# A change to a kernel

A Trainium2 kernel in raw Bass. Each change is traced through the code before it is run; then its result is given, and at the end why.

## The inputs

The reference program's inputs, by name, type and shape:

~~~text
x: float32 [4, 512, 512]
ctx_2048: float32 [4, 512, 512]
mask_BxS2_bk0: bool [4, 512]
L0_attn_q_w: float32 [512, 512]
L0_attn_q_b: float32 [512]
L0_attn_kv_w: float32 [1024, 512]
L0_attn_kv_b: float32 [1024]
L0_attn_o_w: float32 [512, 512]
L0_xattn_gamma: float32 []
L0_ffn_w_gate: float32 [2048, 512]
L0_ffn_w_up: float32 [2048, 512]
L0_ffn_w_down: float32 [512, 2048]
L1_attn_Wqkv: float32 [512, 1536]
L1_attn_bqkv: float32 [1536]
L1_attn_Wo: float32 [512, 512]
L1_attn_bo: float32 [512]
L1_ffn_gate_up_packed: int32 [2816, 64]
L1_ffn_gate_up_scales: float16 [4, 2816]
L1_ffn_down_packed: int32 [512, 176]
L1_ffn_down_scales: float16 [11, 512]
~~~

## The kernel

This version passes the check below. Parts that the changes do not touch are left out, as marked.

~~~python
from contextlib import ExitStack
import concourse.bass as bass
import numpy as np
from concourse import mybir
F32 = mybir.dt.float32
F32R = mybir.dt.float32r
BF16 = mybir.dt.bfloat16
F16 = mybir.dt.float16
I32 = mybir.dt.int32
U32 = mybir.dt.uint32
U8 = mybir.dt.uint8
U16 = mybir.dt.uint16
# ... lines 13 to 15 left out
P = 128
B, S, D = 4, 512, 512
NT = S // P
NF = D // P
LOWEST = -3.0e38
LN_EPS = 1e-5
ROUND = 1.5 * 2.0 ** 23
# ... lines 23 to 26 left out
    def sbuf(self, name, shape, dt=F32, side="left"):
        return self.tiles.enter_context(self.nc.sbuf_tensor(f"{self.stage}_{name}", shape, dt, side=side))
    def sem(self, name):
        self.sems.append(self.names.enter_context(self.nc.semaphore(f"{self.stage}_{name}")))
        return self.sems[-1]
# ... lines 32 to 38 left out
        for sem in self.sems:
# ... lines 40 to 47 left out
def transpose_tiles(pe, bank, source, ident, tiles=4):
    for k in range(tiles):
        last = pe.transpose(bank[:, k * P:(k + 1) * P], source[:, k, :], ident)
    return last
def split_matmuls(pe, bank, lhs, rhs, tiles, before=None):
# ... lines 53 to 56 left out
        last = pe.matmul(bank, lhs(a, k), rhs(c, k), start=n == 0, stop=n == len(steps) - 1)
# ... lines 58 to 60 left out
    for sem, value in waits:
# ... lines 62 to 64 left out
def wait_tile(eng, sem, b, t, per=1, k=None):
# ... lines 66 to 77 left out
        self.X, self.stats, self.mean_var = X, tiles.stats, tiles.mean_var
# ... lines 79 to 101 left out
        self.X, self.stats, self.mean_var = X, tiles.stats, tiles.mean_var
# ... lines 103 to 138 left out
        act.activation(self.tile(b, t), self.tile(b, t), ACT.Identity, bias=self.var[:, i:i + 1],
                       scale=self.rstd[:, i:i + 1]).then_inc(self.normed, 1)
# ... lines 141 to 149 left out
def rope_attention(nc, block, names, pairs, x_in, xT_in, qk_wT, v_w, o_wT, qk_bias, qk_bias_turned, v_bias, cos, sin, X, norm_tiles, banks, ident):
    NQ = 2 * NF
    with ExitStack() as ctx:
        m = Memory(nc, ctx, names, "rope")
        wT = m.sbuf("wT", [P, 2, NF, 2, D], F32R)
        xt = m.sbuf("xt", [P, NF, S])
        fold = m.sbuf("fold", [P, 2, NF, D], F32R)
        bias = m.sbuf("bias", [P, NQ])
        bias_turned = m.sbuf("bias_turned", [P, NQ])
        v_column = m.sbuf("v_column", [P, NF])
# ... lines 160 to 169 left out
        neg = m.sbuf("neg", [P, NT])
        total = m.sbuf("total", [P, NT])
        inverse = m.sbuf("inverse", [P, NT])
# ... lines 173 to 188 left out
        consts, v_loaded, o_loaded = (m.sem(n) for n in ("consts", "v_loaded", "o_loaded"))
# ... lines 190 to 198 left out
        v_ready, v_biased, v_high, v_low = (m.sem(n) for n in ("v_ready", "v_biased", "v_high", "v_low"))
        scores_ready, neg_ready, probs_ready, p_turned, p_high, p_low = (
            m.sem(n) for n in ("scores_ready", "neg_ready", "probs_ready", "p_turned", "p_high", "p_low"))
        out_ready, inverted = m.sem("out_ready"), m.sem("inverted")
# ... lines 203 to 321 left out
        def _(dve):
# ... lines 323 to 332 left out
            def rotate(b, o):
# ... lines 334 to 339 left out
                for half in range(2):
                    to = slice(64 * half, 64 * half + 64)
                    at = slice(64 - 64 * half, 128 - 64 * half)
# ... lines 343 to 468 left out
class TernaryWeights:
# ... lines 470 to 476 left out
        self.first = m.sbuf("first", [P, self.CHUNK], BF16, side="right")
# ... lines 478 to 483 left out
        self.ones_set, self.summed, self.totals, self.spread, self.measured, self.rated, self.clipped, self.kept = (
            m.sem(n) for n in ("ones_set", "summed", "totals", "spread", "measured", "rated", "clipped", "kept"))
# ... lines 486 to 501 left out
    def total(self, dve, of, n):
# ... lines 503 to 509 left out
    def shifted(self, n):
# ... lines 511 to 517 left out
    def shift_by_act(self, act, n):
        act.wait_ge(self.rated, n // 8 + 1)
        act.activation(self.chunks[n], self.chunks[n], ACT.Copy, scale=self.rate[:, n // 4:n // 4 + 1],
                       bias=ROUND).then_inc(self.shifted_by_act, 1)
# ... lines 522 to 535 left out
class HeadPairs:
# ... lines 537 to 539 left out
        self.ctx_in, self.X = ctx_in, X
# ... lines 541 to 550 left out
    def load(self, sp, g):
        b, pair = divmod(g, NT)
        for half in range(2):
            for h in range(2):
                to, at = slice(64 * half, 64 * half + 64), slice(64 * h, 64 * h + 64)
# ... lines 556 to 576 left out
def head_attention(nc, block, names, past, pairs, start, ctxT_in, gamma_in, w_ternary, weights, X, norm_tiles, banks, ident):
    DH, NH = 64, 2
# ... lines 579 to 582 left out
    BY_ACT = (1, 3, 4, 6, 7)
# ... lines 584 to 589 left out
    with ExitStack() as ctx:
# ... lines 591 to 596 left out
        neg = m.sbuf("neg", [P, 2, TILES])
        total = m.sbuf("total", [P, 2, TILES])
        inverse = m.sbuf("inverse", [P, 2, TILES])
        spread = m.sbuf("spread", [P, 2, D])
# ... lines 601 to 607 left out
        scores_ready, neg_ready, probs_ready, p_turned, kept_by_act, kept_by_dve = (
            m.sem(n) for n in ("scores_ready", "neg_ready", "probs_ready", "p_turned", "kept_by_act", "kept_by_dve"))
        inverted, o_ready, spread_ready, spread_kept, scaled = (
            m.sem(n) for n in ("inverted", "o_ready", "spread_ready", "spread_kept", "scaled"))
# ... lines 612 to 752 left out
        def _(pe):
            for n in range(ALL + TILES):
# ... lines 755 to 780 left out
                if g >= 1 and k in (4, 6):
# ... lines 782 to 789 left out
                    for f in (f0, f0 + 1):
                        for hh in range(NH):
                            at = slice(DH * hh, DH * hh + DH)
                            last = pe.matmul(banks[5 + j % 2][at, :], cT[:, b % 2, f, pair * P + DH * hh:pair * P + DH * hh + DH],
                                             pT[:, j % 2, hh, f], start=f == 0, stop=f == NF - 1)
                    if f0 == 2:
                        last.then_inc(o_ready, 1)
                        pe.wait_ge(gamma_ready, 1)
                        pe.wait_ge(inverted, j + 1)
                        if j >= 1:
                            pe.wait_ge(spread_kept, j)
                        if g == MEANS:
                            pe.wait_ge(weights.measured, 1)
                        for qq in range(NF):
                            for hh in range(NH):
                                at = slice(DH * hh, DH * hh + DH)
                                one = inverse[:, j % 2, hh * NF + qq:hh * NF + qq + 1].to_broadcast([P, DH])
                                last = pe.matmul(banks[7][at, qq * P:(qq + 1) * P], one, gamma_eye[:], start=True, stop=True)
                        last.then_inc(spread_ready, 1)
            start.turn_q(pe, 0)
        return Past(norm, names, m.sems)
class TernaryStart:
# ... lines 812 to 818 left out
        self.weights, self.hadamard, self.X, self.banks, self.ident = weights, hadamard, X, banks, ident
# ... lines 820 to 835 left out
    def quantized(self, dve, t):
        i = slice(t % NT, t % NT + 1)
        x = self.X[:, t // NT, t % NT, :]
        if t == 0:
            dve.tensor_copy(self.eye16[:], self.ident).then_inc(self.eye_ready, 1)
# ... lines 841 to 844 left out
        dve.reciprocal(self.rate[:, i], self.step_x[:, i]).then_inc(self.rated, 1)
# ... lines 846 to 851 left out
        dve.tensor_scalar(self.q[:, t % 2], self.q32[:], ROUND + self.QB - 1, ROUND, ALU.min,
                          ALU.subtract).then_inc(self.q_ready, 1)
# ... lines 854 to 860 left out
    def keep_q(self, act, t, bank=None):
        act.wait_ge(self.q_turned, t + 1)
        source = (self.banks[5][:] if bank is None else bank).bitcast(BF16)
        act.activation(self.qT[:, t % 2].rearrange("p f n -> p (f n)"), source[:, 0:D], ACT.Copy).then_inc(self.qT_ready, 1)
class CausalStart:
    DH, GH = 32, 4
# ... lines 867 to 871 left out
    def __init__(self, nc, names, begin, top, gpsimd_copies, wqkv, qk_bias, X, banks, ident):
        m = self.m = Memory(nc, None, names, "causal_start")
        self.nc, self.begin, self.end, self.top, self.bottom = nc, begin, begin, top, top
        self.wqkv, self.qk_bias, self.X, self.banks, self.ident = wqkv, qk_bias, X, banks, ident
        GH = self.GH
        self.wH, self.wL = self.right("wH", [P, NF, 3 * D]), self.right("wL", [P, NF, 3 * D])
        self.raw = nc.alloc_sbuf_tensor_at("causal_raw", [P, NF, 3 * D], F32, offset=self.bottom)
        self.xT = self.right("xT", [P, 2, NF, S])
        self.qk = self.left("qk", [P, 2, 2, S], F32R)
# ... lines 881 to 890 stand in the diff
        self.bias_loaded, self.warmed, self.masks, self.scaled_bias = (
            m.sem(n) for n in ("bias_loaded", "warmed", "masks", "scaled_bias"))
# ... lines 893 to 895 left out
    def left(self, name, shape, dt=F32):
        size = -(-int(np.prod(shape[1:])) * 4 // 32) * 32
        self.end += size
        return self.nc.alloc_sbuf_tensor_at(f"causal_{name}", shape, dt, offset=self.end - size)
# ... lines 900 to 911 left out
    def load_bias(self, sp):
        sp.dma_start(self.bias[:], self.qk_bias).then_inc(self.bias_loaded, 16)
# ... lines 914 to 918 left out
    def q_lows(self, dve, n):
        w, c = self.PIECES[n]
        dve.wait_ge(self.w_high, n + 1)
        dve.scalar_tensor_tensor(out=self.piece(self.wL, w, c), in0=self.piece(self.raw, w, c), scalar=self.SCALE,
                                 in1=self.piece(self.wH, w, c).bitcast(F32), op0=ALU.mult, op1=ALU.subtract).then_inc(self.q_low, 1)
    def kv_lows(self, pool, n):
        w, c = self.PIECES[n]
        pool.wait_ge(self.w_high, n + 1)
        pool.tensor_tensor(self.piece(self.wL, w, c), self.piece(self.raw, w, c),
                           self.piece(self.wH, w, c).bitcast(F32), ALU.subtract).then_inc(self.kv_low, 1)
# ... lines 929 to 933 left out
    def warm(self, act):
        act.wait_ge(self.bias_loaded, 16)
        act.activation(self.extra[:, 0:1], self.bias[:, 0:1], ACT.Exp).then_inc(self.warmed, 1)
    def scale_bias(self, dve):
        dve.wait_ge(self.warmed, 1)
        dve.tensor_scalar(self.bias[:, 0:NF], self.bias[:, 0:NF], self.SCALE, None, ALU.mult).then_inc(self.scaled_bias, 1)
    def turn_x(self, pe, f):
        transpose_tiles(pe, self.banks[f], self.X[:, 0][:, :, f * P:(f + 1) * P], self.ident).then_inc(self.x_turned, 1)
    def x_highs(self, act, f):
        act.wait_ge(self.x_turned, f + 1)
        act.activation(self.xT[:, 0, f], self.banks[f][:], ACT.Copy).then_inc(self.x_high, 1)
    def x_lows(self, dve, f):
        dve.wait_ge(self.x_high, f + 1)
        dve.tensor_tensor(self.xT[:, 1, f], self.banks[f][:], self.xT[:, 0, f].bitcast(F32), ALU.subtract).then_inc(self.x_low, 1)
    def project(self, pe, j):
        self.wait_split(pe, j, 0)
        pe.wait_ge(self.x_low, NF)
        w, at = (self.wH, self.wL), slice(j * D, j * D + P)
        split_matmuls(pe, self.banks[j][:], lambda a, k: w[a][:, k, at], lambda c, k: self.xT[:, c, k], NF).then_inc(self.qk_ready, 1)
    def column(self, G, j):
        return self.bias[:, j * NF + G % NF:j * NF + G % NF + 1]
    def high(self, act, G, j, bank):
# ... lines 956 to 958 left out
        if G:
            for copies in self.stacked[j]:
                act.wait_ge(copies, 16 * 3 * self.GH // 2 * G)
        act.activation(self.qk[:, j, 0], bank[:], ACT.Identity, bias=self.column(G, j)).then_inc(self.qk_high, 1)
    def low(self, dve, G, j, bank):
        dve.wait_ge(self.qk_high, 2 * G + j + 1)
        dve.scalar_tensor_tensor(out=self.qk[:, j, 1], in0=bank[:], scalar=self.column(G, j),
                                 in1=self.qk[:, j, 0].bitcast(F32), op0=ALU.add, op1=ALU.subtract).then_inc(self.qk_low, 1)
    def stack(self, eng, G, j, by):
        DH, to = self.DH, (self.qS, self.kS)[j]
        eng.wait_ge(self.qk_low, 2 * G + j + 1)
        for c, part in enumerate(self.PARTS[j]):
            for h in (2 * by, 2 * by + 1):
                eng.dma_start(to[DH * c:DH * c + DH, G % 2, h].bitcast(F32),
                              self.qk[DH * h:DH * h + DH, j, part].bitcast(F32)).then_inc(self.stacked[j][by], 16)
# ... lines 974 to 982 left out
def ternary_ffn(nc, block, names, past, start, then, w_ternary, weights, X, norm_tiles, banks, ident):
# ... lines 984 to 990 left out
    with ExitStack() as ctx:
# ... lines 992 to 1328 left out
        def _(pe):
# ... lines 1330 to 1392 left out
            def step(t):
                gate_up(t, 0)
                if t == 2:
                    pe.wait_ge(weights.totals, 2)
                    pe.matmul(banks[4][:, 0:1], weights.ones[:], weights.sums2[:, 2:3], start=True,
                              stop=True).then_inc(weights.spread, 1)
# ... lines 1399 to 1428 left out
            then.project(pe, 1)
            down(LAST - 1)
# ... lines 1431 to 1437 stand in the diff
    MASKED = first.MASKED
    TILE = (3, 3, 3, 3, 2, 2, 2, 2, 1, 1, 0)
    FIRST = (0, 1, 2, 3, 0, 1, 2, 3, 0, 2, 0)
    HEADS = (1, 1, 1, 1, 1, 1, 1, 1, 2, 2, 4)
    UNITS = ((3, 0), (3, 1), (3, 2), (3, 3), (2, 0), (2, 1), (2, 2), (1, 0), (1, 1), (0, 0))
    NU = len(UNITS) + 1
    ROW = (0, 4, 7, 9)
    TURN = (5, 6, 7, 8, 9, 10, 11, 12, 13, 14, 15)
    BY_ACT = (1, 3, 4, 5, 7, 8, 9)
# ... lines 1447 to 1450 left out
    SUMS = 3
    TURN_X = ((5, 7), (6, 6), (8, 6), (9, 7))
    COPIES = 16 * 3 * GH // 2
    LATER = (NT - 1) * GH
    with ExitStack() as ctx:
# ... lines 1456 to 1471 stand in the diff
        flat = pT[:].rearrange("p r h t -> p (r h t)")
        bo = spread[:]
        at_tile = (None, 7 * GH * P, 4 * GH * P, 0)
        def probs_of(i):
            if i == 0:
                return probs_of(2)[:, :, 0:P]
            return probs[:, at_tile[i]:at_tile[i] + (i + 1) * GH * P].rearrange("p (h s) -> p h s", h=GH)
# ... lines 1479 to 1495 stand in the diff
            return 0
        def bank_of(G, j):
            return banks[7 if j and G % NF in (1, 0) else 6]
        def exps_done(n):
            G, k = divmod(n, STEPS)
            return G * NT * GH + sum(HEADS[:k + 1])
        def unit_kept(n):
            G, u = divmod(n, NU)
            first = sum(one in BY_ACT for one in range(u))
# ... lines 1505 to 1513 left out
        def stack(eng, G, j, by):
# ... lines 1515 to 1517 left out
            first.stack(eng, G, j, by)
        @block.sync
        def _(sp):
            stack(sp, 0, 0, 0)
            stack(sp, 0, 1, 0)
# ... lines 1523 to 1529 stand in the diff
                stack(sp, G, 1, 0)
                if G == NF + 5:
                    past.clear(sp, norm.var_ready)
            sp.wait_ge(qk_ready, 2 * GROUPS)
            start.load(sp)
        @block.gpsimd
        def _(pool):
            past.over(pool)
# ... lines 1538 to 1544 stand in the diff
            first.kv_lows(pool, 9)
            stack(pool, 1, 1, 1)
            first.kv_lows(pool, 11)
            for G in range(1, GROUPS + 1):
                b, g = divmod(G, NF)
                if G % NF in (2, 0):
# ... lines 1551 to 1554 left out
                    pool.wait_ge(x_turned, (past_b + 1) * NF)
                    pool.wait_ge(scores_ready, (G - 1) * STEPS + 1)
                    for t in (0, 1) if G % NF else (2, 3):
# ... lines 1558 to 1563 stand in the diff
        @block.scalar
        def _(act):
            past.over(act)
            def x_highs(b, f, bank):
                act.wait_ge(x_turned, b * NF + f + 1)
                act.activation(xT[:, 0, f], banks[bank][:], ACT.Copy).then_inc(x_high, 1)
            def keep(G, u):
                act.wait_ge(p_turned, G * NU + u + 1)
                act.wait_ge(values_done, G)
                i, j = UNITS[u]
                act.activation(pT[:, ROW[j] + i - j].rearrange("p h t -> p (h t)"), banks[3 + (G * NU + u) % 2][:],
                               ACT.Copy).then_inc(kept_by_act, 1)
            def keep_v(b, t):
                act.wait_ge(v_ready, b * NT + t + 1)
                act.wait_ge(values_done, b * NF)
                act.activation(v[:, t], banks[6 + t % 2][:], ACT.Copy).then_inc(v_kept, 1)
            def exps(n):
# ... lines 1581 to 1583 left out
                if i == 0:
                    act.wait_ge(p_turned, G * NU + 5)
                elif G:
                    act.wait_ge(p_turned, (G - 1) * NU + (None, 9, 10, 4)[i])
                for one in range(heads):
                    at = columns.start + one
                    act.activation(probs_of(i)[:, h + one], view[:, one], ACT.Exp, bias=neg[:, G % 2, at:at + 1],
# ... lines 1591 to 1599 stand in the diff
                act.activation(spread[:], banks[7][:], ACT.Copy).then_inc(spread_kept, 1)
            for n in range(GROUPS * STEPS + 10):
                G, k = divmod(n, STEPS)
                b, g = divmod(G, NF)
                for u in BY_ACT:
                    if (k - TURN[u] - 1) % STEPS == 0 and 0 <= (n - TURN[u] - 1) // STEPS < GROUPS:
                        keep((n - TURN[u] - 1) // STEPS, u)
                if G + 1 < GROUPS and k - late(G + 1) in (PROJECT[0][-1] + 1, PROJECT[1][-1] + 1):
                    first.high(act, G + 1, (PROJECT[0][-1] + 1, PROJECT[1][-1] + 1).index(k - late(G + 1)), bank_of(G + 1, (PROJECT[0][-1] + 1, PROJECT[1][-1] + 1).index(k - late(G + 1))))
# ... lines 1609 to 1620 stand in the diff
                if G >= 1 and k == 0:
                    own_weights(G - 1)
        @block.vector
        def _(dve):
            past.over(dve)
            norm.constants(dve)
            def x_lows(b, f, bank):
                dve.wait_ge(x_high, b * NF + f + 1)
                dve.tensor_tensor(xT[:, 1, f], banks[bank][:], xT[:, 0, f].bitcast(F32), ALU.subtract).then_inc(x_low, 1)
            def keep(G, u):
                dve.wait_ge(p_turned, G * NU + u + 1)
                dve.wait_ge(values_done, G)
                i, j = UNITS[u]
                dve.tensor_copy(pT[:, ROW[j] + i - j].rearrange("p h t -> p (h t)"),
                                banks[3 + (G * NU + u) % 2][:]).then_inc(kept_by_dve, 1)
            def tops(n):
# ... lines 1637 to 1640 left out
                if heads == 1:
                    dve.copy_predicated(own_tile[:, 0], mask[:], lowest[:, 0:1].to_broadcast([P, P])).then_inc(masked, 1)
                else:
                    dve.copy_predicated(own_tile, mask[:].unsqueeze(1).to_broadcast([P, heads, P]),
                                        lowest[:, 0:1].unsqueeze(1).to_broadcast([P, heads, P])).then_inc(masked, 1)
                dve.wait_ge(masked, n + 1)
                if i == NT - 1:
                    dve.tensor_reduce(neg[:, G % 2, columns], view, AX, ALU.max, negate=True).then_inc(neg_ready, 1)
                else:
                    dve.tensor_reduce(neg[:, G % 2, columns], view, AX, ALU.max, negate=True).then_inc(tops_ready, 1)
                    dve.wait_ge(tops_ready, G * (STEPS - GH) + k - GH + 1)
                    dve.tensor_scalar(neg[:, G % 2, columns], neg[:, G % 2, columns], -MASKED, None,
                                      ALU.min).then_inc(neg_ready, 1)
            def invert(G):
# ... lines 1655 to 1661 stand in the diff
                old = total[:, G % 2]
# ... lines 1663 to 1678 stand in the diff
                if G >= NF and G % NF == 0:
                    dve.wait_ge(out_ready, G // NF * NT)
                dve.tensor_tensor(oT[:, G % NF], banks[5][:], spread[:], ALU.mult).then_inc(o_scaled, 1)
# ... lines 1682 to 1688 stand in the diff
                dve.tensor_tensor(X[:, b, t, :], banks[OUT[t][1]][:], X[:, b, t, :], ALU.add).then_inc(norm.summed, 1)
            for n in range(GROUPS * STEPS + 11):
                G, k = divmod(n, STEPS)
                b, g = divmod(G, NF)
                for u in (u for u in range(1, NU - 1) if u not in BY_ACT):
# ... lines 1694 to 1709 left out
                    past.norm.scale(dve, 0, B * NT - 4 + n)
                if n == 7:
                    keep_bias()
                if g == 1 and k == SUMS + 1 and G < GROUPS:
                    keep_tails(b)
                for f in range(NF):
                    if b + 1 < B and n - b * NF * STEPS == 2 * STEPS + TURN_X[f][0] + 1:
# ... lines 1717 to 1723 stand in the diff
                    invert(G - 1)
                if 1 <= b < B:
# ... lines 1726 to 1738 left out
        def _(pe):
            w = (wH, wL)
            def turn_x(b, f, bank):
# ... lines 1742 to 1744 left out
                if bank == 7:
                    pe.wait_ge(spread_kept, b * NF - (3 if f == 0 else 2))
                elif f > 1:
                    pe.wait_ge(x_low, b * NF + f)
                transpose_tiles(pe, banks[bank], X[:, b][:, :, f * P:(f + 1) * P], ident).then_inc(x_turned, 1)
            def project(G, j, n):
                at = slice(j * D + G % NF * P, j * D + (G % NF + 1) * P)
                a, c = PASSES[n]
                if n == 0:
                    if G < NF:
                        first.wait_split(pe, j, G)
                    pe.wait_ge(x_high, (G // NF + 1) * NF)
                    pe.wait_ge(x_low, G // NF * NF + 3)
                    if bank_of(G, j) is banks[7]:
                        pe.wait_ge(spread_kept, max(G - 2, 0))
# ... lines 1760 to 1763 left out
                    if G % NF == 2 and j == 0:
                        pe.wait_ge(v_kept, G // NF * NT + 3)
# ... lines 1766 to 1771 left out
            def project_v(b, t):
                if b == 0:
                    first.wait_split(pe, 2, NF - 1)
                if t % 2:
                    pe.wait_ge(spread_kept, b * NF)
                else:
                    pe.wait_ge(qk_low, 2 * (b * NF + 2))
                if t >= 2:
                    pe.wait_ge(v_kept, b * NT + t - 1)
                split_matmuls(pe, banks[6 + t % 2][:], lambda a, k: xT[:, a, k, t * P:(t + 1) * P],
                              lambda a, k: w[a][:, k, 2 * D:3 * D], NF).then_inc(v_ready, 1)
            def sum_values(b):
                pe.wait_ge(v_kept, (b + 1) * NT)
                if b == 0:
                    pe.wait_ge(bias_kept, 1)
                pe.wait_ge(o_scaled, b * NF)
# ... lines 1788 to 1794 stand in the diff
                view, i, h, heads, _ = tile(n)
                if k == 0:
# ... lines 1797 to 1804 left out
            def turn(G, u):
                n = G * NU + u
                i, j = UNITS[u]
                pe.wait_ge(probs_ready, G * NT * GH + GH * (NT - i))
                if n >= 2:
                    pe.wait_ge(*unit_kept(n - 2))
# ... lines 1811 to 1822 stand in the diff
                pe.wait_ge(*unit_kept(G * NU + 8))
# ... lines 1824 to 1830 stand in the diff
                                  pT[:, ROW[j]:ROW[j] + NT - j, h], start=j == 0, stop=False, skip_group_check=True)
                last.then_inc(values_done, 1)
# ... lines 1833 to 1853 stand in the diff
                    if t == 2:
                        pe.wait_ge(v_kept, (b + 2) * NT)
# ... lines 1856 to 1859 left out
                for k in range(NF):
                    last = pe.matmul(banks[bank][:], oT[:, k, t * P:(t + 1) * P], w_o[:, k], start=k == 0, stop=k == NF - 1)
# ... lines 1862 to 1868 stand in the diff
            score(0)
            past.over(pe)
            for n in range(GROUPS * STEPS + 9):
                G, k = divmod(n, STEPS)
                b, g = divmod(G, NF)
                if n + 1 < GROUPS * STEPS:
                    score(n + 1)
                for u in range(NU - 1):
                    if (k - TURN[u]) % STEPS == 0 and 0 <= (n - TURN[u]) // STEPS < GROUPS:
# ... lines 1878 to 1884 stand in the diff
                        tail(G - 1)
                    if k == SPREAD:
                        spread_inverse(G - 1)
                if G + 1 < GROUPS:
# ... lines 1889 to 1909 left out
        return Past(norm, names, m.sems + first.m.sems)
GU = 1408
NI = GU // P
class Fp4Weights:
# ... lines 1914 to 1958 left out
    def unpack(self, act, i):
        act.wait_ge(self.packed, i + 1)
        act.activation(self.values[:, :, i], self.bits[:, i % 2].bitcast(F16), ACT.Copy, scale=self.UNPACK).then_inc(self.unpacked, 1)
    def sort(self, act, b, t, X):
        act.activation(self.x_sorted[:, t].rearrange("p (g n j) -> p g n j", g=self.NG, n=4),
                       X[:, b, t, :].rearrange("p (g j n) -> p g n j", g=self.NG, n=4), ACT.Copy).then_inc(self.sorted_x, 1)
# ... lines 1965 to 1967 left out
        self.ctx_in, self.ctxT_in, self.mask_in, self.X, self.banks, self.ident = ctx_in, ctxT_in, mask_in, X, banks, ident
# ... lines 1969 to 1973 left out
        self.mask = self.place("mask", [P, S], U8)
# ... lines 1975 to 2009 left out
def memory_attention(nc, block, names, past, start, weights, then, fp4_in, X, norm_tiles, banks, ident):
# ... lines 2011 to 2019 left out
    with ExitStack() as stack:
        m = Memory(nc, stack, names, "memory")
        start.room(m)
        raw_turned, raw, mask, drop, xT = start.raw_turned, start.raw, start.mask, start.drop, start.xT
# ... lines 2024 to 2031 left out
        neg = m.sbuf("neg", [P, NT])
        warmed = m.sbuf("warmed", [P, 1])
        total = m.sbuf("total", [P, NT])
        inverse = m.sbuf("inverse", [P, NT])
# ... lines 2036 to 2041 left out
        scores_ready, tops_ready, neg_ready, probs_ready, p_turned, p_high, p_low = (
            m.sem(n) for n in ("scores_ready", "tops_ready", "neg_ready", "probs_ready", "p_turned", "p_high", "p_low"))
        inverted, factors, read = (m.sem(n) for n in ("inverted", "factors", "read"))
# ... lines 2045 to 2303 left out
        self.weights, self.d_packed, self.d_scales, self.banks, self.ident = weights, d_packed, d_scales, banks, ident
# ... lines 2305 to 2330 left out
def fp4_ffn(nc, block, names, past, start, weights, out, X, norm_tiles, banks, ident):
# ... lines 2332 to 2334 left out
    STEPS = B * NI
    SLOTS = 3
    PAST_STATISTICS, PAST_SCALE = NI + 1, (NI + 6, NI + 7)
    ENDS = [(b, range(NT)) for b in range(B - 1)] + [(B - 1, range(0, 2)), (B - 1, range(2, NT))]
    with ExitStack() as stack:
# ... lines 2340 to 2349 left out
        inverse = m.sbuf("inverse", [P, NT])
# ... lines 2351 to 2390 left out
        def _(pool):
# ... lines 2392 to 2396 left out
            def invert(k):
                pool.wait_ge(meaned, k + 1)
                at = columns(ENDS[k])
                pool.tensor_tensor(inverse[:, at], mean_square[:, at], norm.power[:, at], ALU.pow).then_inc(rooted, 1)
            def root(k):
                pool.wait_ge(norm.var_ready, k + 1)
                at = columns(ENDS[k])
# ... lines 2404 to 2434 left out
            for k in (B - 1, B):
                at, done = columns(ENDS[k]), ENDS[k][1].stop
# ... lines 2437 to 2446 left out
        def _(act):
# ... lines 2448 to 2453 left out
            def first(n):
# ... lines 2455 to 2521 left out
        def _(dve):
# ... lines 2523 to 2563 left out
            def mean(k):
                b, tiles = ENDS[k]
                dve.wait_ge(squared, b * NT + tiles.stop)
                at = columns(ENDS[k])
# ... lines 2568 to 2575 left out
            def variance(k):
                b, tiles = ENDS[k]
                dve.wait_ge(norm.averaged, b * NT + tiles.stop)
                at = columns(ENDS[k])
# ... lines 2580 to 2703 left out
def decoder_kernel(nc, ins, out):
    with ExitStack() as ctx:
        X = ctx.enter_context(nc.sbuf_tensor("X", [P, B, NT, D], F32))
        eye = ctx.enter_context(nc.sbuf_tensor("eye", [P, P], F32))
        norm_tiles = [NormTiles(nc, ctx, n) for n in range(2)]
        banks = [ctx.enter_context(nc.psum_tensor(f"bank{n}", [P, 512], F32)) for n in range(8)]
        ident = eye[:]
        eye_ready = ctx.enter_context(nc.semaphore("eye_ready"))
        gpsimd_copies = [ctx.enter_context(nc.semaphore(f"{x}_stacked_by_gpsimd")) for x in "qk"]
        with nc.Block() as block:
# ... lines 2714 to 2730 left out
            with ExitStack() as shared:
# ... lines 2732 to 2741 left out
                causal_start = CausalStart(nc, causal_names, ternary_start.begin, top, gpsimd_copies, i["wqkv"], i["causal_bias"], X, banks, ident)
                ternary = ternary_ffn(nc, block, ternary_names, heads, ternary_start, causal_start, w_ternary, weights, X, norm_tiles[0], banks, ident)
                heads.names.close()
            ternary.sems += weights.m.sems + ternary_start.m.sems
# ... lines 2746 to 2752 stand in the diff
                weights = Fp4Weights(nc, shared, names())
                fp4_in = (i["gu_packed"], i["gu_scales"])
                fp4_names = names()
                fp4_start = Fp4Start(nc, fp4_names, weights, i["d_packed"], i["d_scales"], banks, ident)
                memory = memory_attention(nc, block, memory_names, causal, start, weights, fp4_start, fp4_in, X, norm_tiles[0], banks, ident)
# ... lines 2758 to 2766 left out
def rope_tables():
# ... lines 2768 to 2770 left out
    cos, sin = np.cos(angles).astype(np.float32), np.sin(angles).astype(np.float32)
    return np.concatenate([cos, cos]), np.concatenate([-sin, sin])
def hadamard(n):
    h = np.ones((1, 1), np.float32)
    while h.shape[0] < n:
# ... lines 2776 to 2790 stand in the diff
    gu_order = np.stack([order, order + GU], axis=1).reshape(-1)
    gu_halfwords = ca(a["L1_ffn_gate_up_packed"]).view(np.uint16)[gu_order]
    d_halfwords = ca(a["L1_ffn_down_packed"]).view(np.uint16).T
    d_rows = [np.arange(P), P + np.arange(P)] + [
        np.concatenate([2 * P + np.arange(96), 2 * P + 32 * j + np.arange(32)]) for j in range(3)]
    d_groups = np.stack([r[::32] // 32 for r in d_rows])
    return {
# ... lines 2798 to 2800 left out
        "d_scales": ca(a["L1_ffn_down_scales"][d_groups].transpose(1, 0, 2))[:, None],
        "x": ca(a["x"]), "xT": ca(a["x"].transpose(0, 2, 1)),
        "ctx": ca(a["ctx_2048"]), "ctxT": ca(a["ctx_2048"].transpose(0, 2, 1)),
        "gamma": ca(a["L0_xattn_gamma"]).reshape(1, 1),
        "w_gate": ca(a["L0_ffn_w_gate"].T), "w_up": ca(a["L0_ffn_w_up"].T), "w_down": ca(a["L0_ffn_w_down"].T),
# ... lines 2806 to 2812 stand in the diff
        "v_bias": ca(a["L0_attn_kv_b"][D:].reshape(NF, P).T), "cos": ca(cos), "sin": ca(sin),
    }
def kernel(**inputs):
# ... lines 2816 to 2822 stand in the diff
    decoder_kernel(nc, ins, out)
    result = run_bass_kernel_spmd(nc, [{f"in_{name}": a for name, a in arrays.items()}], core_ids=[0])
    return result.results[0]["out"]
~~~

## The check

Each version is built for the chip and then run in the instruction-level simulator with its race detector on. The run must end, and the outputs must be finite and agree with the reference within bounds. A version can fail by a data race, a semaphore race, a deadlock, NaN or inf, wrong values, a read of memory that it has not written, or a refusal by the build. The simulator fills memory that was never written with NaN and refuses most reads of bytes that still belong to an earlier tile. The race detector takes semaphore waits and drains, with what follows from them, as order. Queue order serves between TensorE's matmuls and transposes, except in the row-tile case below; on another engine it does not order a compute instruction's write after an earlier compute instruction's read, whatever the distance. It also counts as data races, when nothing orders them, two engines on one PSUM bank and 32-partition quadrant, reads included; two matmuls from different row tiles of one tiling mode into one bank and quadrant; and two Pool instructions in which different Q7 cores both read or both write the same 16 partitions, the cores being counted from each operand's start partition. A wait on an engine's compute instruction covers its earlier compute instructions. Most reads of SBUF or PSUM bytes last written under another tensor's name are refused, padding included.

## Change 1, to the kernel above

~~~diff
--- before.py
+++ after.py
@@ -881,10 +881,7 @@
         self.bias, self.extra = self.left("bias", [P, 2 * NF]), self.left("extra", [P, NT * GH])
         self.mask, self.lowest = self.left("mask", [P, P], I32), self.left("lowest", [P, 1])
         self.neg, self.total = self.left("neg", [P, 2, NT * GH]), self.left("total", [P, 2, NT * GH])
-        self.weight = self.left("weight", [P, (NT - 1) * NT * GH])
-        self.count, self.inverse = self.left("count", [P, NT * GH]), self.left("inverse", [P, NT * GH])
-        self.v_column, self.weightT = self.left("v_column", [P, NF]), self.left("weightT", [P, (NT - 1) * P])
-        self.step_in = self.left("step_in", [P, NT - 1, (NT - 1) * GH])
+        self.count, self.v_column = self.left("count", [P, NT * GH]), self.left("v_column", [P, NF])
         self.end = begin + TernaryStart.SIZE
         self.qS, self.kS = self.left("qS", [P, 2, GH, S], F32R), self.left("kS", [P, 2, GH, S], F32R)
         self.w_loaded = [m.sem(f"w_loaded_{n}") for n in range(len(self.PIECES))]
@@ -1431,7 +1428,7 @@
             turn_y(LAST)
             down(LAST)
         return Past(norm, names, m.sems)
-def causal_attention(nc, block, names, past, first, start, v_bias, wo, bo_row, later, own_head, X, norm_tiles, banks, ident):
+def causal_attention(nc, block, names, past, first, start, v_bias, wo, bo_row, later, own_head, inverse_head, X, norm_tiles, banks, ident):
     DH, GH = first.DH, first.GH
     GROUPS = B * NF
     STEPS = 11
@@ -1456,16 +1453,17 @@
         m = Memory(nc, ctx, names, "causal")
         first.room(m)
         wH, wL, xT, qS, kS = first.wH, first.wL, first.xT, first.qS, first.kS
-        mask, lowest, neg, total, weight = first.mask, first.lowest, first.neg, first.total, first.weight
-        count, extra, inverse, v_column, wT = first.count, first.extra, first.inverse, first.v_column, first.weightT
-        step_in = first.step_in
+        mask, lowest, neg, total = first.mask, first.lowest, first.neg, first.total
+        count, extra, v_column = first.count, first.extra, first.v_column
+        step_in = m.sbuf("step_in", [P, NT - 1, P])
+        own, of_head = m.sbuf("own", [P, P]), m.sbuf("of_head", [P, P], F32R)
+        cols, colsT = m.sbuf("cols", [P, NT * (P + GH)]), m.sbuf("colsT", [P, S], F32R)
         w_o = m.sbuf("w_o", [P, NF, D])
         o_bias = m.sbuf("o_bias", [P, D])
         v = m.sbuf("v", [P, NT, D])
         probs = m.sbuf("probs", [P, GH * 9 * P])
         pT = m.sbuf("pT", [P, 10, GH, P])
-        tails_own = m.sbuf("tails_own", [64, D])
-        tails, own = tails_own[0:LATER], tails_own[32:32 + LATER]
+        tails = m.sbuf("tails", [P, D], F32R)
         spread = m.sbuf("spread", [P, S])
         oT = m.sbuf("oT", [P, NF, S])
         norm = Norm(m, X, norm_tiles)
@@ -1479,17 +1477,19 @@
         wo_loaded, consts, counts, bias_ready, bias_kept, biased = (
             m.sem(n) for n in ("wo_loaded", "consts", "counts", "bias_ready", "bias_kept", "biased"))
         x_turned, x_high, x_low, qk_ready, qk_low = first.x_turned, first.x_high, first.x_low, first.qk_ready, first.qk_low
-        v_ready, v_kept, sums_ready, tails_kept = (m.sem(n) for n in ("v_ready", "v_kept", "sums_ready", "tails_kept"))
+        v_ready, v_kept, sums_ready, tails_ready, tails_high, tails_kept = (
+            m.sem(n) for n in ("v_ready", "v_kept", "sums_ready", "tails_ready", "tails_high", "tails_kept"))
         (q_stacked, k_stacked) = first.stacked
         scores_ready, masked, tops_ready, neg_ready, probs_ready, p_turned, kept_by_act, kept_by_dve = (
             m.sem(n) for n in ("scores_ready", "masked", "tops_ready", "neg_ready", "probs_ready", "p_turned",
                                "kept_by_act", "kept_by_dve"))
-        weights_ready, counted, wholed, inverted, spread_ready, spread_kept = (
-            m.sem(n) for n in ("weights_ready", "counted", "wholed", "inverted", "spread_ready", "spread_kept"))
+        weights_ready, counted, wholed, inverted, cols_high, spread_ready, spread_kept = (
+            m.sem(n) for n in ("weights_ready", "counted", "wholed", "inverted", "cols_high", "spread_ready", "spread_kept"))
         values_done, o_ready, o_scaled, out_ready = (m.sem(n) for n in ("values_done", "o_ready", "o_scaled", "out_ready"))
+        table_ready = m.sem("table_ready")
         later_tiles = slice(0, LATER)
-        padded = weight[:, 0:(NT - 1) * LATER].rearrange("p (i c) -> p i c", c=LATER)
-        own_columns = weight[:].rearrange("p (i c) -> p i c", c=LATER + GH)[:, :, 0:GH]
+        shifted = cols[:].rearrange("p (i c) -> p i c", c=P + GH)[:, :, 0:P].rearrange("p i (a r) -> p i a r", a=4)
+        own_columns, inverse_columns = shifted[:, 0:NT - 1, :, 0:GH], shifted[:, :, :, 16:16 + GH]
         def by_tile(columns):
             return columns.rearrange("p (i h) -> p i h", h=GH)
         def late(G):
@@ -1523,7 +1523,7 @@
             past.over(sp)
             sp.dma_start(w_o[:], rows(wo)).then_inc(wo_loaded, 16)
             for to, source in ((v_column[:], v_bias), (bo, bo_row.to_broadcast([P, D])),
-                               (step_in[:], later[:, :, 0:LATER]), (own, own_head[0:LATER])):
+                               (step_in[:], later), (own[:], own_head), (oT[:, 0, 0:P], inverse_head)):
                 sp.dma_start(to, source).then_inc(consts, 16)
             for G in range(1, GROUPS):
                 stack(sp, G, 0, 0)
@@ -1538,7 +1538,11 @@
             past.norm.root(pool, 0, B * NT - 1)
             for i in range(NT):
                 pool.memset(count[:, i * GH:(i + 1) * GH], float(P * (NT - 1 - i))).then_inc(counts, 1)
-            pool.memset(weight[:], 0.0).then_inc(counts, 1)
+            pool.memset(cols[:], 0.0).then_inc(counts, 1)
+            def tail_lows(b):
+                pool.wait_ge(tails_high, b + 1)
+                for at in (slice(32, 64), slice(96, P)):
+                    pool.tensor_tensor(tails[at], spread[at], tails[at].bitcast(F32), ALU.subtract).then_inc(tails_kept, 1)
             for n in (4, 5, 6, 7):
                 first.kv_lows(pool, n)
             stack(pool, 1, 0, 1)
@@ -1558,6 +1562,9 @@
                         pool.tensor_tensor(X[:, past_b, t, :], X[:, past_b, t, :], o_bias[:], ALU.add).then_inc(biased, 1)
                 if 1 < G < GROUPS:
                     stack(pool, G, 0, 1)
+                if g == 2:
+                    tail_lows(b)
+                if 1 < G < GROUPS:
                     stack(pool, G, 1, 1)
                 if b and g == 2:
                     norm.root(pool, b - 1)
@@ -1591,9 +1598,18 @@
                                    accum_out=total[:, G % 2, at:at + 1]).then_inc(probs_ready, 1)
             def own_weights(G):
                 act.wait_ge(*((counted, G) if G else (counts, NT + 1)))
-                act.activation(own_columns, by_tile(neg[:, G % 2, later_tiles]), ACT.Exp,
-                               bias=lowest[:, 0:1]).then_inc(weights_ready, 1)
+                act.wait_ge(p_turned, G * NU)
+                act.activation(own_columns, by_tile(neg[:, G % 2, later_tiles]).unsqueeze(2).to_broadcast([P, NT - 1, 4, GH]),
+                               ACT.Exp, bias=lowest[:, 0:1]).then_inc(weights_ready, 1)
+            def col_highs(G):
+                act.wait_ge(p_turned, (G + 1) * NU)
+                act.wait_ge(spread_ready, G)
+                act.activation(colsT[:], banks[3 + ((G + 1) * NU - 1) % 2][:], ACT.Copy).then_inc(cols_high, 1)
+            def tail_highs(b):
+                act.wait_ge(tails_ready, b + 1)
+                act.activation(tails[:], spread[:], ACT.Copy).then_inc(tails_high, 1)
             def keep_spread(G):
+                act.wait_ge(tails_kept, 2 * (G // NF + 1))
                 act.wait_ge(spread_ready, G + 1)
                 if G >= 1:
                     act.wait_ge(o_scaled, G)
@@ -1609,12 +1625,19 @@
                 for f in range(NF):
                     if b + 1 < B and n - b * NF * STEPS == 2 * STEPS + TURN_X[f][0] + 1:
                         x_highs(b + 1, f, TURN_X[f][1])
+                if G >= 1 and k == TURN[NU - 1] + 1 - STEPS:
+                    col_highs(G - 1)
                 if G >= 1 and k == SPREAD + 1:
                     keep_spread(G - 1)
                 if G < GROUPS:
                     exps(n)
+                if g == 1 and k == SUMS + 1 and G < GROUPS:
+                    tail_highs(b)
                 if n < 8:
                     first.w_highs(act, n + 4)
+                if n == 8:
+                    act.wait_ge(consts, 16 * 5)
+                    act.activation(of_head[:], oT[:, 0, 0:P], ACT.Copy).then_inc(table_ready, 1)
                 for t in range(NT):
                     if g == (VALUE[t] + 1) // STEPS and k == (VALUE[t] + 1) % STEPS and G < GROUPS:
                         keep_v(b, t)
@@ -1655,7 +1678,7 @@
                 if G == 0:
                     dve.wait_ge(counts, NT + 1)
                 dve.wait_ge(weights_ready, G + 1)
-                dve.tensor_tensor(by_tile(extra[:, later_tiles]), own_columns, by_tile(count[:, later_tiles]),
+                dve.tensor_tensor(by_tile(extra[:, later_tiles]), own_columns[:, :, 0], by_tile(count[:, later_tiles]),
                                   ALU.mult).then_inc(counted, 1)
                 dve.wait_ge(counted, G + 1)
                 dve.wait_ge(probs_ready, (G + 1) * NT * GH)
@@ -1663,16 +1686,15 @@
                 dve.tensor_tensor(old[:, later_tiles], old[:, later_tiles], extra[:, later_tiles],
                                   ALU.add).then_inc(wholed, 1)
                 dve.wait_ge(wholed, G + 1)
-                if G >= 1:
-                    dve.wait_ge(spread_ready, G)
-                dve.reciprocal(inverse[:], old).then_inc(inverted, 1)
+                dve.wait_ge(p_turned, G * NU)
+                dve.reciprocal(inverse_columns, by_tile(old).unsqueeze(2).to_broadcast([P, NT, 4, GH])).then_inc(inverted, 1)
             def keep_bias():
                 dve.wait_ge(bias_ready, 1)
                 dve.tensor_tensor(o_bias[:], banks[5][:], bo, ALU.add).then_inc(bias_kept, 1)
-            def keep_weights(G):
-                dve.wait_ge(p_turned, (G + 1) * NU)
-                dve.wait_ge(o_ready, G)
-                dve.tensor_copy(wT[0:LATER], banks[3 + ((G + 1) * NU - 1) % 2][0:LATER, 0:(NT - 1) * P]).then_inc(kept_by_dve, 1)
+            def col_lows(G):
+                dve.wait_ge(cols_high, G + 1)
+                dve.tensor_tensor(colsT[64:P], banks[3 + ((G + 1) * NU - 1) % 2][64:P], colsT[64:P].bitcast(F32),
+                                  ALU.subtract).then_inc(kept_by_dve, 1)
             def scale_output(G):
                 dve.wait_ge(spread_kept, G + 1)
                 dve.wait_ge(o_ready, G + 1)
@@ -1682,7 +1704,8 @@
             def keep_tails(b):
                 dve.wait_ge(sums_ready, b + 1)
                 dve.wait_ge(o_ready, b * NF)
-                dve.tensor_tensor(tails, banks[5][0:LATER], own, ALU.mult).then_inc(tails_kept, 1)
+                dve.tensor_tensor(spread[:].rearrange("p (g c) -> p g c", g=NF), banks[5][:].rearrange("p (g c) -> p g c", g=NF),
+                                  own[:].unsqueeze(1).to_broadcast([P, NF, P]), ALU.mult).then_inc(tails_ready, 1)
             def add_output(b, t):
                 dve.wait_ge(biased, (b + 1) * NT)
                 dve.wait_ge(out_ready, b * NT + t + 1)
@@ -1717,7 +1740,7 @@
                         x_lows(b + 1, f, TURN_X[f][1])
                 if G >= 1:
                     if k == TURN[NU - 1] + 1 - STEPS:
-                        keep_weights(G - 1)
+                        col_lows(G - 1)
                     if k == SPREAD + 2:
                         scale_output(G - 1)
                 if G >= 1 and k == INVERT:
@@ -1788,7 +1811,7 @@
                 if b:
                     pe.wait_ge(norm.summed, (b - 1) * NT + 2)
                 for j in range(NT - 1):
-                    last = pe.matmul(banks[5][0:LATER], step_in[:, j], v[:, j + 1], start=j == 0, stop=j == NT - 2)
+                    last = pe.matmul(banks[5][:], step_in[:, j], v[:, j + 1], start=j == 0, stop=j == NT - 2)
                 last.then_inc(sums_ready, 1)
             def score(n):
                 G, k = divmod(n, STEPS)
@@ -1811,12 +1834,13 @@
                 for h in range(GH):
                     last = pe.transpose(banks[3 + n % 2][:, h * P:(h + 1) * P], probs_of(i)[:, h, j * P:(j + 1) * P], ident)
                 last.then_inc(p_turned, 1)
-            def turn_weights(G):
+            def turn_columns(G):
                 n = G * NU + NU - 1
                 pe.wait_ge(weights_ready, G + 1)
+                pe.wait_ge(inverted, G + 1)
                 pe.wait_ge(*unit_kept(n - 2))
-                for i in range(NT - 1):
-                    last = pe.transpose(banks[3 + n % 2][0:LATER, i * P:(i + 1) * P], padded[:, i], ident)
+                for i in range(NT):
+                    last = pe.transpose(banks[3 + n % 2][:, i * P:(i + 1) * P], cols[:, i * P:(i + 1) * P], ident)
                 last.then_inc(p_turned, 1)
             def values(G):
                 b, g = divmod(G, NF)
@@ -1824,7 +1848,7 @@
                 pe.wait_ge(*unit_kept(G * NU + 9))
                 pe.wait_ge(v_kept, (b + 1) * NT)
                 pe.wait_ge(o_scaled, G)
-                pe.wait_ge(tails_kept, b + 1)
+                pe.wait_ge(tails_kept, 2 * (b + 1))
                 for j in range(NT):
                     for h in range(GH):
                         last = pe.matmul(banks[5][DH * h:DH * h + DH, j * P:], v[:, j, g * P + DH * h:g * P + DH * h + DH],
@@ -1833,21 +1857,18 @@
             def tail(G):
                 g = G % NF
                 pe.wait_ge(*unit_kept(G * NU + NU - 1))
-                pe.matmul(banks[5][:, 0:(NT - 1) * P], tails[:, g * P:(g + 1) * P], wT[0:LATER], start=False, stop=True,
+                pe.matmul(banks[5][:, 0:(NT - 1) * P], tails[:, g * P:(g + 1) * P], colsT[:, 0:(NT - 1) * P], start=False, stop=True,
                           skip_group_check=True).then_inc(o_ready, 1)
             def spread_inverse(G):
-                pe.wait_ge(inverted, G + 1)
+                if G == 0:
+                    pe.wait_ge(table_ready, 1)
                 pe.wait_ge(spread_kept, G)
                 pe.wait_ge(qk_low, min(2 * (G + 3), 2 * GROUPS))
                 if G % NF == 0 and G:
                     pe.wait_ge(norm.summed, G // NF * NT)
                 if G % NF == 1 and G // NF + 1 < B:
                     pe.wait_ge(x_low, (G // NF + 1) * NF + 1)
-                for i in range(NT):
-                    for h in range(GH):
-                        one = inverse[:, i * GH + h:i * GH + h + 1].to_broadcast([P, DH])
-                        last = pe.matmul(banks[7][DH * h:DH * h + DH, i * P:(i + 1) * P], one, ident, start=True, stop=True)
-                last.then_inc(spread_ready, 1)
+                pe.matmul(banks[7][:], of_head[:], colsT[:], start=True, stop=True).then_inc(spread_ready, 1)
             def output(b, t, bank):
                 pe.wait_ge(o_scaled, (b + 1) * NF)
                 if b + 1 < B:
@@ -1862,7 +1883,7 @@
                 last.then_inc(out_ready, 1)
             def fold_bias():
                 pe.wait_ge(wo_loaded, 16)
-                pe.wait_ge(consts, 16 * 4)
+                pe.wait_ge(consts, 16 * 5)
                 for k in range(NF):
                     last = pe.matmul(banks[5][:], v_column[:, k:k + 1].to_broadcast([P, P]), w_o[:, k], start=k == 0, stop=k == NF - 1)
                 last.then_inc(bias_ready, 1)
@@ -1878,7 +1899,7 @@
                         turn((n - TURN[u]) // STEPS, u)
                 if G >= 1:
                     if k == TURN[NU - 1] - STEPS:
-                        turn_weights(G - 1)
+                        turn_columns(G - 1)
                     if k == VALUES:
                         values(G - 1)
                     if k == TAIL:
@@ -2746,7 +2767,7 @@
             memory_names = names()
             start = MemoryStart(nc, memory_names, i["ctx"], i["ctxT"], i["mask"], X, banks, ident)
             causal = causal_attention(nc, block, causal_names, ternary, causal_start, start, i["causal_v_bias"], i["wo"], i["bo"],
-                                      i["later"], i["own_head"], X, norm_tiles[1], banks, ident)
+                                      i["later"], i["own_head"], i["inverse_head"], X, norm_tiles[1], banks, ident)
             ternary.names.close()
             weight_names.close()
             with ExitStack() as shared:
@@ -2776,15 +2797,19 @@
         h = np.block([[h, h], [h, -h]])
     return h
 def causal_tables():
-    later, own_head = np.zeros((P, NT - 1, P), np.float32), np.zeros((P, D), np.float32)
-    for i in range(NT - 1):
+    later, own_head, inverse_head = np.zeros((P, NT - 1, P), np.float32), np.zeros((P, P), np.float32), np.zeros((P, P), np.float32)
+    for i in range(NT):
         for h in range(4):
-            later[:, i:, i * 4 + h] = 1
-            own_head[i * 4 + h] = np.arange(D) // 32 % 4 == h
-    return later, own_head
+            for quadrant in range(0, P, 32):
+                if i < NT - 1:
+                    later[:, i:, quadrant + i * 4 + h] = 1
+                    own_head[quadrant + i * 4 + h] = np.arange(P) // 32 == h
+                if quadrant in (0, 64):
+                    inverse_head[quadrant + 16 + i * 4 + h] = np.arange(P) // 32 == h
+    return later, own_head, inverse_head
 def lay_out(a):
     cos, sin = (np.stack([t * np.float32(P ** -0.5), t], axis=1) for t in rope_tables())
-    later, own_head = causal_tables()
+    later, own_head, inverse_head = causal_tables()
     ca = np.ascontiguousarray
     qk_bias = np.concatenate([a["L0_attn_q_b"], a["L0_attn_kv_b"][:D]]).reshape(2 * NF, P)
     order = hidden_order()
@@ -2806,7 +2831,7 @@
         "hadamard": hadamard(P),
         "wqkv": ca(a["L1_attn_Wqkv"]), "causal_bias": ca(a["L1_attn_bqkv"][:2 * D].reshape(2 * NF, P).T),
         "causal_v_bias": ca(a["L1_attn_bqkv"][2 * D:].reshape(NF, P).T), "wo": ca(a["L1_attn_Wo"]),
-        "bo": ca(a["L1_attn_bo"][None]), "later": later, "own_head": own_head,
+        "bo": ca(a["L1_attn_bo"][None]), "later": later, "own_head": own_head, "inverse_head": inverse_head,
         "mask": ca(a["mask_BxS2_bk0"])[:, None],
         "q_wT": ca(a["L0_attn_q_w"].T), "k_wT": ca(a["L0_attn_kv_w"][:D].T), "v_w": ca(a["L0_attn_kv_w"][D:]), "o_wT": ca(a["L0_attn_o_w"].T),
         "qk_bias": ca(qk_bias.T), "qk_bias_turned": ca(np.roll(qk_bias, P // 2, axis=1).T),
@@ -2816,7 +2841,7 @@
     from concourse.bacc import Bacc
     from concourse.bass_utils import run_bass_kernel_spmd
     arrays = lay_out({name: np.asarray(value) for name, value in inputs.items()})
-    nc = Bacc("TRN2", target_bir_lowering=False, num_devices=1)
+    nc = Bacc("TRN2", target_bir_lowering=False, num_devices=1, dynamic_dma_scratch_size=8192)
     ins = {name: nc.dram_tensor(f"in_{name}", a.shape, mybir.dt.from_np(a.dtype), kind="ExternalInput").ap()
            for name, a in arrays.items()}
     out = nc.dram_tensor("out", (B, S, D), F32, kind="ExternalOutput").ap()
~~~

### Trace

1. Hunks, in order.
- `CausalStart`: drops `weight`, `inverse`, `weightT`, `step_in`.
- Signature: adds `inverse_head`.
- Allocations: `step_in` [P,3,128], `own`, `of_head` (F32R), `cols` [P,528], `colsT` [P,512] F32R; `tails` becomes [P,512] F32R.
- Semaphores: `tails_ready`, `tails_high`, `cols_high`, `table_ready`; views `own_columns`, `inverse_columns` of `cols`.
- Sync: five constant DMAs, the fifth into `oT[:, 0, 0:P]`.
- GpSimd: memset of `cols`; `tail_lows` at `g == 2`.
- ScalarE: `own_weights` broadcast four times; `col_highs`, `tail_highs`; a wait in `keep_spread`; copy into `of_head` at `n == 8`.
- VectorE: `invert` writes `inverse_columns`; `col_lows` replaces `keep_weights`; `keep_tails` writes `spread`.
- TensorE: `sum_values` on 128 partitions of bank 5; `turn_columns` four full transposes into bank 3/4; `values` waits `2 * (b + 1)`; `tail` reads `colsT`; `spread_inverse` one matmul into bank 7; `consts` 80.
- Host tables; `dynamic_dma_scratch_size=8192`.

2. Layout of `cols`. `own_columns[:, i, a, h]` sits at column 132i + 32a + h. The transpose reads blocks of 128, so in block i this is row 32a + 4i + h of `colsT`. `inverse_columns` gives row 32a + 16 + 4i + h. The largest column is 396 + 96 + 19 = 511, inside block 3. Host tables index `quadrant + i * 4 + h` and `quadrant + 16 + i * 4 + h`, the same rows. Other columns hold the memset zero; `own_weights(0)` waits `counts` 5, which covers it.

3. Arithmetic of the split. `tails` after `tail_lows`: quadrants 0 and 2 high, 1 and 3 low. `colsT` after `col_lows`: quadrants 0, 1 high, 2, 3 low. The contraction over 128 rows gives HH + LH + HL + LL, the full product. For the inverse, `inverse_head` picks quadrants 0 and 64: high plus low. Rows 16 to 31 of each quadrant of `tails` are zero since `later` and `own_head` are zero there, and the inverses they meet are finite; `of_head` is zero on the weight rows. Values agree with the old form.

4. Operands. `tail_lows` reads and writes SBUF only, all three operands start at partition 32, then 96, so the two Pool instructions touch different partitions with matching core counts. `col_lows` has one PSUM input and starts at 64 on all operands. `keep_tails` has one PSUM input. `tail` and `spread_inverse` pair F32R with F32R, each written by engine instructions under F32R names; `of_head` is filled by a ScalarE copy after `consts` 80, the full count of five DMAs.

5. Space. New bytes per partition in `causal`: 1536 + 512 + 512 + 2112 + 2048 = 6720; `tails` stays 2048. The scratch goes from 16 KiB to 8 KiB and frees 8192. The total cannot be formed from the printed lines. Whether 8192 bytes hold the descriptors of the GpSimd `stack` DMAs depends on lines left out.

6. `cols` write after read. `own_weights(G)` and the reciprocal in `invert(G)` overwrite what `turn_columns(G - 1)` read; that turn raises `p_turned` to (G−1)·11 + 11 = 11G. G = 1 waits 11, G = 15 waits 165: `wait_ge(p_turned, G * NU)` matches on both engines. `turn_columns(G)` waits `weights_ready` and `inverted` at G + 1. It sits at k = 15 − 11 = 4; the value of `INVERT` is left out, but `invert(G)` waits only on `p_turned` 11G, issued a round earlier, so no cycle runs through TensorE. On VectorE, a cycle would need an instruction ahead of `invert` that waits for later TensorE work; `INVERT` decides that and is not printed.

7. `colsT`. `col_highs(G)` waits `p_turned` 11(G+1) and `spread_ready` G. The removed `o_ready` G wait protected `tail(G - 1)`'s read. `tail` is issued before `spread_inverse` in the printed loop body, and `keep_spread` at `SPREAD + 1` precedes `scale_output` at `SPREAD + 2`, which waits `o_ready`; `TAIL` and `SPREAD` are left out. If `tail(G-1)` precedes `spread_inverse(G-1)`, `spread_ready` G covers it; if not, `p_turned` 11(G+1), raised by TensorE a round later, covers it. `col_lows` waits `cols_high`, separating ScalarE and VectorE on the bank. `tail(G)` waits `unit_kept(G * NU + 10)`, the `kept_by_dve` count that `col_lows` now raises. `spread_inverse` lost `inverted`; it needs `col_lows(G)`. It is ordered behind `tail(G)`'s wait only if `TAIL <= SPREAD`, which is unseen; `tail` follows `values`. Bank reuse: `turn` n waits `unit_kept(n - 2)`, so `col_lows`, itself after `col_highs`, releases it.

8. `spread` as scratch: does `keep_tails(b)` overwrite live data? It runs at G = 4b+1, k = 4, after `sums_ready` b+1. `sum_values(b)` waits `o_scaled` 4b, so `scale_output(4b - 1)`, the last reader, has finished, and that followed `keep_spread(4b - 1)` through `spread_kept`. For b = 0 `spread` is `bo`; `sum_values(0)` waits `bias_kept` 1, which ends that read and carries `consts` 80 through `fold_bias`, covering `own` and `step_in`.

9. After `keep_tails`: `tail_highs` waits `tails_ready`; `tail_lows` waits `tails_high`; next writer `keep_spread(4b)` waits `tails_kept` 2(b+1): 2 for G = 0, 8 for G = 12 to 15. Both increments come from Pool in order, and only even counts are awaited. `tail_highs(b)` overwrites `tails` read by `tail(4b - 1)`; `keep_tails` waits `o_ready` 4b first, so the chain holds. Bank 5: `values(4b)` waits `tails_kept`, downstream of `keep_tails`'s read.

10. Deadlock through GpSimd? `tail_lows(b)` sits in Pool trip G = 4b+2, after `stack(pool, G, 0, 1)`, which waits `qk_low` 2G + 1: the q projection of group 4b+2, issued during round 4b+1. `values(4b)` in the same round waits for `tail_lows`. No cycle arises if that q projection and its high/low copies precede `VALUES`; `PROJECT` and `VALUES` are left out. Before it, at `G % NF == 2`, Pool waits `x_turned` and `scores_ready` (G−1)·11 + 1, score 11(4b+1), issued at the end of round 4b. The `past_b` lines are left out. For b = 3, G = 14 < 16 is reached; G = 16 has g = 0.

11. `oT[:, 0, 0:P]` as staging. ScalarE reads it at n = 8; first writer `scale_output(0)` waits `spread_kept` 1, raised by a later ScalarE instruction, which covers the read. The DMA follows `past.over(sp)` and writes under the name `oT`.

12. ScalarE order: `col_highs(G-1)` at k = 5 waits for the turn at TensorE k = 4; `tail_highs` at k = 4 waits `keep_tails`, dependent on `sum_values` at k = 3. Each waits one step back, as the loop staggers.

13. Weighing. The printed lines close each new write-after-read pair, and the values recombine exactly. Open points rest on unprinted constants: the `INVERT` placement against `turn_columns`, the q projection against `values`, `TAIL` against `SPREAD`, and space. The riskiest new access is the reuse of `spread` by `keep_tails` and `tail_lows`, closed by `act.wait_ge(tails_kept, 2 * (G // NF + 1))` and the `o_scaled` wait in `sum_values`. The version is expected to pass; a deadlock or a build refusal is the likeliest alternative.

Verdict before the run: it passes the check (chance of passing: 57 in 100).

### Result

The version failed with a data race.

~~~text
RaceCondition: Serialization hazard (Pool instruction with Q7 core 2 reading SBUF partitions 32-47 then Pool instruction with Q7 core 0 reading SBUF partitions 32-47): the earlier instruction is Pool instruction #325 and engine Pool is only synchronized with Pool instructions through #316 when the current instruction issues; two Q7 cores both reading, or both writing, the same 16 SBUF partitions at the same time can corrupt data and hang the Pool engine (seen on trn2 hardware). Make the Pool engine wait for the earlier instruction's completion before it issues the current one.
Earlier instruction:
I-10277 :  PL TensorTensor out=[dt.float32@X_set+512:[[8192, 128], [1, 512]]] in=[dt.float32@X_set+512:[[8192, 128], [1, 512]], dt.float32@causal_o_bias_set:[[512, 128], [1, 512]]] op=AluOpType.add  update:S[causal_biased]++1
Current instruction:
I-10288 :  PL TensorTensor wait:S[causal_tails_high]>=1 out=[dt.float32r@causal_tails_set+16384:[[512, 32], [1, 512]]] in=[dt.float32@causal_spread_set+16384:[[512, 32], [1, 512]], dt.float32@causal_tails_set+16384:[[512, 32], [1, 512]]] op=AluOpType.subtract  update:S[causal_tails_kept]++1
~~~

## Trying a fix

The message names two Pool instructions. #325 is the add on `X[:, 0, 1, :]` over 128 partitions, so core 2 reads partitions 32-47. The current one is the first subtract of `tail_lows(0)`; its operands start at partition 32, so core 0 reads 32-47. Pool knows of its own work only through #316. Both belong to trip G = 2, and `tails_high` 1 says nothing of the add. The change's `slice(32, 64)` and `slice(96, P)` set this off; step 4 compared the two slices only with each other. A repair can make Pool wait for its latest add. Two adds on each even G give `biased` 4b + 2 at `tail_lows(b)`. The same slip lies behind the subtracts: `norm.root(pool, b - 1)` likely spans all partitions. A wait for `tails_kept` 2(b + 1) at the end of `tail_lows` separates it and whatever follows.

~~~diff
--- before.py
+++ after.py
@@ -1541,7 +1541,9 @@
             pool.memset(cols[:], 0.0).then_inc(counts, 1)
             def tail_lows(b):
+                pool.wait_ge(biased, b * NT + 2)
                 pool.wait_ge(tails_high, b + 1)
                 for at in (slice(32, 64), slice(96, P)):
                     pool.tensor_tensor(tails[at], spread[at], tails[at].bitcast(F32), ALU.subtract).then_inc(tails_kept, 1)
+                pool.wait_ge(tails_kept, 2 * (b + 1))
             for n in (4, 5, 6, 7):
                 first.kv_lows(pool, n)
~~~

`biased` reaches 2, 6, 10 and 14 at the four `tail_lows` calls, and a wait on the last add covers Pool's earlier compute instructions. `tails_kept` 2, 4, 6 and 8 closes the other side. Both waits count only increments that Pool has already issued, so they add no cycle, and later increments follow the waits. The count of adds rests partly on left-out lines. A fault hidden behind the first, in the new orders on `spread` or `colsT`, is the larger risk. Chance of passing: 77 in 100.

The patched version passed the check.

The run confirms that the check passes with both waits; the patched version was not run on a chip. `biased` 4b + 2 cures the reported fault and keeps the subtracts on GpSimd. The closing `tails_kept` wait was not tested alone, and that `norm.root` needs it is a guess at left-out lines. It gives up an overlap: `stack(pool, G, 1, 1)` is now issued only after the subtracts complete. Placed just before `norm.root`, the wait would leave that overlap.

## Why change 1 failed

The deciding rule is in the check's description: Q7 cores are counted from each operand's start partition, and two unordered Pool instructions may not read, or write, the same 16 partitions through different cores. Before the change the Pool compute instructions whose operands are printed in full start at partition 0, so each group of 16 falls to the same core in all of them; `piece` and `norm.root` are left out.

The message reports corruption and hangs on trn2. The Trainium skill, "GPSIMD Engine Reference", agrees that consecutive Pool instructions are no barrier between cores.

The trace in hindsight. Step 4 stopped short: "all three operands start at partition 32, then 96, so the two Pool instructions touch different partitions with matching core counts." That holds for the two subtracts, but the step took it as enough and left out their Pool neighbours. Step 6's "`invert(G)` waits only on `p_turned` 11G" is false: the printed lines of `invert` also wait for `weights_ready`, `counted`, `probs_ready` and `wholed`. That did not cause this failure. Step 10 stood at the very place, "Before it, at `G % NF == 2`, Pool waits `x_turned` and `scores_ready`", but tested only for deadlock and passed over the printed line below those waits, `pool.tensor_tensor(X[:, past_b, t, :], X[:, past_b, t, :], o_bias[:], ALU.add)`. Its "The `past_b` lines are left out" holds at most for the lines that set `past_b`; the wait and the add that use it are printed. Step 13's "The printed lines close each new write-after-read pair" weighed only that kind of pair, while this hazard is read against read, across different tensors. The counts in steps 2, 6 and 9 recount correctly.

To carry over. When a change adds, moves or re-slices a GpSimd compute instruction, count its Q7 cores from each operand's start partition and compare them with the earlier and later Pool instructions on the same partitions, whatever the tensor. Where different cores would both read, or both write, the same 16 partitions, the later instruction must be ordered after the earlier one's completion, by a wait or an explicit drain unless existing waits or drains already do it.
